# LayerNorm, involution and residual, then LayerNorm and a top-2 expert network

A Trainium2 kernel in raw Bass, and a series of changes to it. Each change is traced through the code, then its result is given.

The kernel walks the image in groups of four rows for two of the four batch entries, with `T = 2 * W` pixels on the partitions, and gives each group a slot of eight steps. Five hand-written queues run the same slots with fixed lags: sync loads and stores, scalar normalises and applies the activations, gpsimd folds products and takes reciprocal roots, vector multiplies, adds and does the gating, and tensor does the matmuls and transposes. The eight PSUM banks are held for the whole kernel, and `misc` is shared by the small transposes and matmuls. Weights and features are split into high and low parts so that float32r matmuls keep precision. Order between queues comes only from named semaphores that count up over the whole run, each wait naming the count it needs.

## The inputs

The reference program's inputs, by name, type and shape:

~~~text
x: float32 [4, 56, 56, 128]
L0_conv_w_reduce: float32 [128, 32]
L0_conv_gamma: float32 [32]
L0_conv_beta: float32 [32]
L0_conv_mean: float32 [32]
L0_conv_var: float32 [32]
L0_conv_w_span: float32 [32, 784]
L0_conv_b_span: float32 [784]
L0_ffn_gate_w: float32 [128, 8]
L0_ffn_gate_b: float32 [8]
L0_ffn_W1: float32 [8, 128, 256]
L0_ffn_b1: float32 [8, 256]
L0_ffn_W2: float32 [8, 256, 128]
L0_ffn_b2: float32 [8, 128]
~~~

## The kernel

This version passes the check below.

~~~python
from contextlib import ExitStack
import concourse.bass as bass
from concourse import mybir
F32 = mybir.dt.float32
F32R = mybir.dt.float32r
U32 = mybir.dt.uint32
ALU = mybir.AluOpType
ACT = mybir.ActivationFunctionType
AX = mybir.AxisListType
def metaformer_kernel(nc, x, w_reduce, gamma, beta, mean, var, w_span, b_span,
                      gate_w, gate_b, W1, b1, W2, b2, out):
    B, H, W, C = x.shape
    CR = w_reduce.shape[1]
    E = gate_w.shape[1]
    HID = W1.shape[2]
    K = 7
    PAD = K // 2
    G = w_span.shape[1] // (K * K)
    CG = C // G
    assert B == 4 and C == 128 and CR == 32 and HID == 2 * 128
    T = 2 * W
    R = 4
    N = R * T
    QN = H // R
    STEPS = 2 * R
    assert STEPS == E
    WP = W + 2 * PAD
    HP = H + 2 * PAD
    JS = [(0, 4), (4, 3)]
    FOLDS = [2, 2]
    ROWC = K * C
    KR = 3 * CR + 2
    LN1_EPS, LN2_EPS, BN_EPS = 1e-6, 1e-5, 1e-3
    LAG_IN, LAG_OUT, LAG_ADD = 13, 14, 15
    def group(q, bo, d):
        return q + (bo + d) // 2, (bo + d) % 2
    def expert_at(q, bo, u, lag):
        d, e = divmod(u - lag, STEPS)
        return (*group(q, bo, d), e)
    def exists(q):
        return not isinstance(q, int) or 0 <= q < QN
    def some(value):
        return not isinstance(value, int) or value > 0
    ctx = ExitStack()
    with ctx:
        def sb(name, shape, dt=F32):
            return ctx.enter_context(nc.sbuf_tensor(name, shape, dt))
        def bank(name):
            return ctx.enter_context(nc.psum_tensor(name, [128, 512], F32))
        def sem(name):
            return ctx.enter_context(nc.semaphore(name))
        ident = sb("ident", [128, 128])
        minus_half = sb("minus_half", [128, R])
        wred3 = sb("wred3", [128, 3 * CR])
        bn_rows = sb("bn_rows", [4, 3 * CR])
        bn_in = sb("bn_in", [3 * CR, 4])
        bn_ve = sb("bn_ve", [3 * CR, 1])
        bn_rs = sb("bn_rs", [3 * CR, 1])
        bn_scale = sb("bn_scale", [3 * CR, 1])
        bn_ms = sb("bn_ms", [3 * CR, 1])
        bn_bias = sb("bn_bias", [3 * CR, 1])
        wk = sb("wk", [KR, K * K * G], F32R)
        wk_lo = sb("wk_lo", [KR, K * K * G], F32R)
        w1_raw = sb("w1_raw", [128, E * HID])
        w1_hi = sb("w1_hi", [128, E * HID], F32R)
        w1_lo = sb("w1_lo", [128, E * HID], F32R)
        b1_t = sb("b1_t", [128, E * 2])
        w2_t = sb("w2_t", [128, E * 2 * C])
        b2_rows = sb("b2_rows", [R * E, R * C])
        gate_raw = sb("gate_raw", [128, E])
        gate_hi = sb("gate_hi", [128, E], F32R)
        gate_lo = sb("gate_lo", [128, E], F32R)
        gate_bias = sb("gate_bias", [128, R * E])
        expert_no = sb("expert_no", [128, R * E])
        x_in = [sb(f"x_in{i}", [128, R * C]) for i in range(2)]
        st1 = sb("st1", [128, R, 6])
        mv1 = [sb(f"{name}1", [128, R, m] if m > 1 else [128, R])
               for name, m in (("both", 3), ("diff", 1), ("var_in", 1), ("sq", 1))]
        ve1 = sb("ve1", [128, R])
        nm1 = sb("nm1", [128, R])
        rs1 = sb("rs1", [128, R])
        nb1 = sb("nb1", [128, R])
        xn = sb("xn", [128, 2 * HP * C])
        stage = [sb(f"stage{i}", [128, R * C]) for i in range(2)]
        xnT = sb("xnT", [128, N])
        r_lin = sb("r_lin", [128, N])
        rT = [sb(f"rT{i}", [KR, R * 2 * WP], F32R) for i in range(2)]
        prod = [sb(f"prod{i}", [128, JS[i % 2][1] * ROWC]) for i in range(4)]
        convT = sb("convT", [128, N])
        x_res = [sb(f"x_res{i}", [128, R * C]) for i in range(2)]
        t_row = sb("t_row", [128, R * C])
        st2 = sb("st2", [128, R, 6])
        mv2 = [sb(f"{name}2", [128, R, m] if m > 1 else [128, R])
               for name, m in (("both", 3), ("diff", 1), ("var_in", 1), ("sq", 1))]
        ve2 = sb("ve2", [128, R])
        nm2 = sb("nm2", [128, R])
        rs2 = sb("rs2", [128, R])
        nb2 = sb("nb2", [128, R])
        tn = sb("tn", [128, R * C])
        tn_hi = [sb(f"tn_hi{i}", [128, N], F32R) for i in range(2)]
        tn_lo = [sb(f"tn_lo{i}", [128, N], F32R) for i in range(2)]
        logits = sb("logits", [128, R * E])
        lmax = sb("lmax", [128, R])
        lshift = sb("lshift", [128, R * E])
        ex = sb("ex", [128, R * E])
        esum = sb("esum", [128, R])
        erec = sb("erec", [128, R])
        top = sb("top", [128, R, 8])
        topi = sb("topi", [128, R, 8], U32)
        eq0 = sb("eq0", [128, R * E])
        eq1 = sb("eq1", [128, R * E])
        eqs = sb("eqs", [128, R * E])
        exk = sb("exk", [128, R * E])
        cw = [sb(f"cw{i}", [128, R * E]) for i in range(2)]
        cwT = sb("cwT", [R * E, T])
        hT = [[sb(f"hT{i}{f}", [128, N]) for f in range(2)] for i in range(2)]
        acc = [sb(f"acc{i}", [128, R * C]) for i in range(2)]
        kg_bank = [bank("kg0"), bank("kg1")]
        conv_bank = bank("conv")
        misc = bank("misc")
        h_bank = [bank("h0"), bank("h1")]
        y_bank = [bank("y0"), bank("y1")]
        feature_in = sem("feature_in")
        bn_rows_in = sem("bn_rows_in")
        bn_turned = sem("bn_turned")
        expert_in_sb = sem("expert_in_sb")
        wk_row_in = sem("wk_row_in")
        x_in_loaded = [sem(f"x_in_loaded{i}") for i in range(2)]
        stage_loaded = [sem(f"stage_loaded{i}") for i in range(2)]
        x_res_loaded = [sem(f"x_res_loaded{i}") for i in range(2)]
        out_stored = [sem(f"out_stored{i}") for i in range(2)]
        pool_const = sem("pool_const")
        bn_step = sem("bn_step")
        bn_pow = sem("bn_pow")
        bn_ready = sem("bn_ready")
        split_step = sem("split_step")
        wk_lo_ready = sem("wk_lo_ready")
        w1_hi_ready = sem("w1_hi_ready")
        experts_split = sem("experts_split")
        ln1_step = sem("ln1_step")
        mv1_ready = sem("mv1_ready")
        pow1_done = sem("pow1_done")
        rstd1_ready = sem("rstd1_ready")
        xn_ready = sem("xn_ready")
        xt_done = sem("xt_done")
        xnT_ready = sem("xnT_ready")
        feat_done = sem("feat_done")
        feat_read = sem("feat_read")
        feat_ready = sem("feat_ready")
        kg_ready = sem("kg_ready")
        prod_done = sem("prod_done")
        fold_step = sem("fold_step")
        folds_done = sem("folds_done")
        conv_done = sem("conv_done")
        convT_ready = sem("convT_ready")
        back_done = sem("back_done")
        t_done = sem("t_done")
        ln2_step = sem("ln2_step")
        mv2_ready = sem("mv2_ready")
        pow2_done = sem("pow2_done")
        rstd2_ready = sem("rstd2_ready")
        tn_ready = sem("tn_ready")
        tnT_done = sem("tnT_done")
        tn_hi_ready = sem("tn_hi_ready")
        tn_lo_ready = sem("tn_lo_ready")
        gate_done = sem("gate_done")
        logits_read = sem("logits_read")
        soft_step = sem("soft_step")
        shift_ready = sem("shift_ready")
        ex_ready = sem("ex_ready")
        cw_ready = sem("cw_ready")
        cwT_done = sem("cwT_done")
        cwT_ready = sem("cwT_ready")
        b2_done = sem("b2_done")
        b2_added = sem("b2_added")
        h_ready = sem("h_ready")
        gelu_done = sem("gelu_done")
        y_done = sem("y_done")
        y_weighed = sem("y_weighed")
        acc_done = sem("acc_done")
        wk_raw = prod[1][0:KR, 0:K * K * G]
        N_FEATURE = 3 + 1 + 1
        N_EXPERT = 3 + 2 + 2 + R
        block = ctx.enter_context(nc.Block())
        def image_rows(dram, row, bo, bi):
            return dram[2 * bo + bi, bass.ds(row, R), :, :].rearrange("h w c -> w h c")
        def half_rows(tile, bi):
            return tile[bi:T:2, :].rearrange("w (h c) -> w h c", c=C)
        def shifted(tile, r, j):
            lo = 2 * (r * WP + 2 * PAD - j)
            return tile[:, lo:lo + T]
        def interior(tile):
            return tile.rearrange("p (r w) -> p r w", w=2 * WP)[:, :, 2 * PAD:2 * PAD + T]
        @block.sync
        def _(sp):
            def at(value):
                return value if isinstance(value, int) else sp.snap(value)
            def load_x(row, bo):
                for bi in range(2):
                    sp.dma_start(half_rows(x_in[bo], bi), image_rows(x, row, bo, bi)).then_inc(x_in_loaded[bo], 16)
            def load_stage(q, bo):
                n = 2 * q + bo
                lo = at((bo * HP + PAD) * C + R * C * q)
                if some(n - 1):
                    sp.wait_ge(xt_done, n - 1)
                sp.dma_start(stage[bo][0:T, :], xn[0:T, bass.ds(lo, R * C)]) \
                    .then_inc(stage_loaded[bo], 16)
            def slot(q, bo):
                ql, bl = group(q, bo, 3)
                qx, bx = group(q, bo, 1)
                if exists(qx):
                    row = at(R * ql)
                    sp.wait_ge(xn_ready, 2 * q + bo + 2)
                if exists(ql):
                    load_x(row, bl)
                if exists(qx):
                    load_stage(qx, bx)
                qp, bp = group(q, bo, -1)
                if exists(qp):
                    n = 2 * qp + bp
                    row = at(R * qp)
                    if some(n - 1):
                        sp.wait_ge(t_done, n - 1)
                    for bi in range(2):
                        sp.dma_start(half_rows(x_res[bp], bi), image_rows(x, row, bp, bi)) \
                            .then_inc(x_res_loaded[bp], 16)
                qo, bo_ = group(q, bo, -2)
                if exists(qo):
                    store(qo, bo_)
            def load_weights():
                sp.dma_start(w1_raw[:, :].rearrange("p (e h) -> p e h", e=E), W1.rearrange("e d h -> d e h")) \
                    .then_inc(expert_in_sb, 16)
                sp.dma_start(gate_raw[:, :], gate_w).then_inc(expert_in_sb, 16)
                sp.dma_start(gate_bias[0:T, :].rearrange("p (r e) -> p r e", e=E),
                             gate_b.partition_broadcast(T).unsqueeze(1).to_broadcast([T, R, E])) \
                    .then_inc(expert_in_sb, 16)
                with nc.allow_non_contiguous_dma(reason="2048 bias values, once"):
                    for f in range(2):
                        sp.dma_start(b1_t[:, f:2 * E:2], b1[:, f * 128:(f + 1) * 128].rearrange("e p -> p e")) \
                            .then_inc(expert_in_sb, 16)
                for f in range(2):
                    sp.dma_start(w2_t[:, :].rearrange("p (e f c) -> p e f c", e=E, f=2)[:, :, f, :],
                                 W2[:, f * 128:(f + 1) * 128, :].rearrange("e p c -> p e c")) \
                        .then_inc(expert_in_sb, 16)
                sp.wait_ge(pool_const, 9)
                for r in range(R):
                    sp.dma_start(b2_rows[r * E:(r + 1) * E, r * C:(r + 1) * C], b2).then_inc(expert_in_sb, 16)
            def store(q, bo):
                row = at(R * q)
                sp.wait_ge(acc_done, E * (2 * q + bo + 1))
                for bi in (1, 0):
                    sp.dma_start(image_rows(out, row, bo, bi), half_rows(acc[bo], bi)).then_inc(out_stored[bo], 16)
            load_x(0, 0)
            for a in range(3):
                sp.dma_start(wk_raw[a * CR:(a + 1) * CR, :], w_span).then_inc(feature_in, 16)
            sp.dma_start(wk_raw[3 * CR:KR, :], b_span.partition_broadcast(2)).then_inc(feature_in, 16)
            sp.dma_start(wred3[:, :].rearrange("p (a d) -> p a d", a=3),
                         w_reduce.unsqueeze(1).to_broadcast([128, 3, CR])).then_inc(feature_in, 16)
            load_x(0, 1)
            sp.wait_ge(xn_ready, 1)
            load_x(R, 0)
            load_stage(0, 0)
            sp.wait_ge(wk_lo_ready, 1)
            sp.dma_start(wk[KR - 1:KR, :].bitcast(F32), wk_lo[KR - 1:KR, :].bitcast(F32)).then_inc(wk_row_in, 16)
            load_weights()
            for q in range(2):
                slot(q, 0)
                slot(q, 1)
            with sp.Fori(2, QN - 2) as q:
                slot(q, 0)
                slot(q, 1)
            for q in range(QN - 2, QN + 1):
                slot(q, 0)
                slot(q, 1)
            for bo in range(2):
                sp.wait_ge(out_stored[bo], 32 * QN)
        @block.gpsimd
        def _(pool):
            pool.memset(ident[:, :], 0.0).then_inc(pool_const, 1)
            pool.memset(minus_half[:, :], -0.5).then_inc(pool_const, 1)
            for i in range(2):
                pool.memset(rT[i][:, :].bitcast(F32), 0.0).then_inc(pool_const, 1)
            pool.memset(b2_rows[:, :], 0.0).then_inc(pool_const, 1)
            for bo in range(2):
                for top_row in (0, PAD + H):
                    lo = (bo * HP + top_row) * C
                    pool.memset(xn[0:T, lo:lo + PAD * C], 0.0).then_inc(pool_const, 1)
            pool.wait_ge(pool_const, 9)
            pool.affine_select(out=ident[:, :], in_=ident[:, :], compare_op=ALU.not_equal, fill=1.0, base=0,
                               pattern=[[-1, 128]], channel_multiplier=1).then_inc(pool_const, 1)
            pool.wait_ge(pool_const, 10)
            for i in range(2):
                pool.memset(rT[i][3 * CR:KR, :].bitcast(F32), 1.0).then_inc(pool_const, 1)
            pool.wait_ge(pool_const, 12)
            for e in range(E):
                pool.memset(expert_no[:, e:R * E:E], float(e)).then_inc(pool_const, 1)
            pool.wait_ge(bn_step, 2)
            nc.gpsimd.tensor_tensor(bn_rs[:, :], bn_ve[:, :], minus_half[0:3 * CR, 0:1], ALU.pow).then_inc(bn_pow, 1)
            def rstd(n, ve, nm, rs, nb, mv_ready, pow_done, ready, used):
                pool.wait_ge(mv_ready, 2 * n + 2)
                if some(n):
                    pool.wait_ge(used, n)
                nc.gpsimd.tensor_tensor(rs[0:T, :], ve[0:T, :], minus_half[0:T, :], ALU.pow).then_inc(pow_done, 1)
                pool.wait_ge(pow_done, n + 1)
                nc.gpsimd.tensor_tensor(nb[0:T, :], nm[0:T, :], rs[0:T, :], ALU.mult).then_inc(ready, 1)
            def rstd1(q, bo):
                rstd(2 * q + bo, ve1, nm1, rs1, nb1, mv1_ready, pow1_done, rstd1_ready, xn_ready)
            def feat_lo(q, bo):
                n = 2 * q + bo
                pool.wait_ge(feat_read, 2 * n + 2)
                inside = interior(rT[bo][2 * CR:3 * CR, :])
                nc.gpsimd.tensor_tensor(inside, r_lin[2 * CR:3 * CR, :].rearrange("p (r w) -> p r w", w=T),
                                        inside.bitcast(F32), ALU.subtract).then_inc(feat_ready, 1)
                pool.wait_ge(feat_ready, n + 1)
            def folds(q, bo, u):
                m = STEPS * (2 * q + bo) + u
                rows = prod[u % 4][0:T, :].rearrange("p (j i) -> p j i", i=ROWC)
                pool.wait_ge(prod_done, m + 1)
                nc.gpsimd.tensor_tensor(rows[:, :, 0:3 * C], rows[:, :, 0:3 * C], rows[:, :, 3 * C:6 * C],
                                        ALU.add).then_inc(fold_step if FOLDS[u % 2] > 1 else folds_done, 1)
                if FOLDS[u % 2] > 1:
                    fm = m + 1 if FOLDS == [2, 2] else STEPS // 2 * (2 * q + bo) + u // 2 + 1
                    pool.wait_ge(fold_step, fm)
                    nc.gpsimd.tensor_tensor(rows[:, :, 0:C], rows[:, :, 0:C], rows[:, :, 6 * C:7 * C],
                                            ALU.add).then_inc(folds_done, 1)
            def slot(q, bo):
                for u in range(STEPS):
                    if exists(q):
                        folds(q, bo, u)
                    qp, bp = group(q, bo, -1)
                    if u == 2 and exists(qp):
                        rstd(2 * qp + bp, ve2, nm2, rs2, nb2, mv2_ready, pow2_done, rstd2_ready, tn_ready)
                    ql, bl = group(q, bo, 3)
                    if u == 3 and exists(ql):
                        rstd1(ql, bl)
                    qx, bx = group(q, bo, 1)
                    if u == 4 and exists(qx):
                        pool.wait_ge(folds_done, STEPS * (2 * q + bo) + u + 1)
                        feat_lo(qx, bx)
            for d in range(3):
                rstd1(*group(0, 0, d))
                if d == 0:
                    pool.wait_ge(rstd1_ready, 1)
                    feat_lo(0, 0)
            for q in range(2):
                slot(q, 0)
                slot(q, 1)
            with pool.Fori(2, QN - 2) as q:
                slot(q, 0)
                slot(q, 1)
            for q in range(QN - 2, QN + 1):
                slot(q, 0)
                slot(q, 1)
        @block.scalar
        def _(act):
            for v, a in enumerate((gamma, beta, mean, var)):
                act.dma_start(bn_rows[v:v + 1, :].rearrange("o (a d) -> o a d", a=3),
                              a.unsqueeze(0).unsqueeze(0).to_broadcast([1, 3, CR])).then_inc(bn_rows_in, 16)
            def apply1(q, bo):
                n = 2 * q + bo
                act.wait_ge(rstd1_ready, n + 1)
                for r in range(R):
                    ins = act.activation(xn[0:T, bass.ds((bo * HP + PAD + r) * C + R * C * q, C)],
                                         x_in[bo][0:T, r * C:(r + 1) * C], ACT.Identity,
                                         bias=nb1[0:T, r:r + 1], scale=rs1[0:T, r:r + 1])
                ins.then_inc(xn_ready, 1)
            def take_xnT(q, bo):
                n = 2 * q + bo
                act.wait_ge(xt_done, n + 1)
                if some(n):
                    act.wait_ge(feat_done, n)
                act.activation(xnT[:, :], misc[:, 0:N], ACT.Copy).then_inc(xnT_ready, 1)
            def features(q, bo):
                n = 2 * q + bo
                act.wait_ge(feat_done, n + 1)
                if some(n - 1):
                    act.wait_ge(kg_ready, STEPS * (n - 1))
                if some(n):
                    act.wait_ge(feat_ready, n)
                act.activation(interior(rT[bo][0:3 * CR, :]),
                               misc[0:3 * CR, 0:N].rearrange("p (r w) -> p r w", w=T),
                               ACT.Relu, bias=bn_bias[:, :], scale=bn_scale[:, :]).then_inc(feat_read, 1)
                act.activation(r_lin[2 * CR:3 * CR, :], misc[2 * CR:3 * CR, 0:N], ACT.Relu,
                               bias=bn_bias[2 * CR:3 * CR, :], scale=bn_scale[2 * CR:3 * CR, :]) \
                    .then_inc(feat_read, 1)
            def take_conv(q, bo):
                n = 2 * q + bo
                act.wait_ge(conv_done, STEPS * (n + 1))
                if some(n):
                    act.wait_ge(back_done, n)
                act.activation(convT[:, :].rearrange("p (r w) -> p r w", w=T),
                               interior(conv_bank[:, 0:R * 2 * WP]), ACT.Copy).then_inc(convT_ready, 1)
            def apply2(q, bo):
                n = 2 * q + bo
                act.wait_ge(rstd2_ready, n + 1)
                if some(n):
                    act.wait_ge(tnT_done, n)
                for r in range(R):
                    ins = act.activation(tn[0:T, r * C:(r + 1) * C], t_row[0:T, r * C:(r + 1) * C], ACT.Identity,
                                         bias=nb2[0:T, r:r + 1], scale=rs2[0:T, r:r + 1])
                ins.then_inc(tn_ready, 1)
            def take_tn_hi(q, bo):
                n = 2 * q + bo
                act.wait_ge(tnT_done, n + 1)
                if some(n - 1):
                    act.wait_ge(h_ready, 2 * E * (n - 1))
                act.activation(tn_hi[bo][:, :], misc[:, 0:N], ACT.Copy).then_inc(tn_hi_ready, 1)
            def exps(q, bo):
                n = 2 * q + bo
                act.wait_ge(shift_ready, n + 1)
                if some(n):
                    act.wait_ge(cw_ready, n)
                act.activation(ex[0:T, :], lshift[0:T, :], ACT.Exp).then_inc(ex_ready, 1)
            def weigh(q, bo, e):
                m = E * (2 * q + bo) + e
                act.wait_ge(y_done, m + 1)
                if e == 0:
                    act.wait_ge(cw_ready, 2 * q + bo + 1)
                for r in range(R):
                    rows = y_bank[e % 2][0:T, r * C:(r + 1) * C]
                    ins = act.activation(rows, rows, ACT.Copy, scale=cw[bo][0:T, r * E + e:r * E + e + 1])
                ins.then_inc(y_weighed, 1)
            def gelus(q, bo, e):
                m = E * (2 * q + bo) + e
                for f in range(2):
                    act.wait_ge(h_ready, 2 * m + f + 1)
                    if some(m - 1):
                        act.wait_ge(y_done, m - 1)
                    act.activation(hT[e % 2][f][:, :], h_bank[f][:, 0:N], ACT.Gelu,
                                   bias=b1_t[:, 2 * e + f:2 * e + f + 1]).then_inc(gelu_done, 1)
            def slot(q, bo):
                for u in range(STEPS):
                    ql, bl = group(q, bo, 3)
                    qx, bx = group(q, bo, 1)
                    qp, bp = group(q, bo, -1)
                    if u == 6 and exists(qp):
                        exps(qp, bp)
                    qe, be, e = expert_at(q, bo, u, LAG_IN)
                    if exists(qe):
                        gelus(qe, be, e)
                    qe, be, e = expert_at(q, bo, u, LAG_ADD)
                    if exists(qe):
                        weigh(qe, be, e)
                    if u == 1 and exists(qx):
                        take_xnT(qx, bx)
                    if u == 1 and exists(qp):
                        take_conv(qp, bp)
                    if u == 3 and exists(qx):
                        features(qx, bx)
                    if u == 3 and exists(qp):
                        apply2(qp, bp)
                    if u == 4 and exists(qp):
                        take_tn_hi(qp, bp)
                    if u == 4 and exists(ql):
                        apply1(ql, bl)
            for d in range(3):
                apply1(*group(0, 0, d))
                if d == 0:
                    take_xnT(0, 0)
                    act.wait_ge(bn_ready, 2)
                    act.wait_ge(pool_const, 20)
                    features(0, 0)
            slot(0, 0)
            act.wait_ge(expert_in_sb, 16 * N_EXPERT)
            act.activation(w1_hi[:, :], w1_raw[:, :], ACT.Copy).then_inc(w1_hi_ready, 1)
            slot(0, 1)
            slot(1, 0)
            slot(1, 1)
            with act.Fori(2, QN - 2) as q:
                slot(q, 0)
                slot(q, 1)
            for q in range(QN - 2, QN + 1):
                slot(q, 0)
                slot(q, 1)
        @block.vector
        def _(dve):
            def moments(n, src, st, both, diff, var_in, sq, ve, nm, eps, step, ready, used):
                for r in range(R):
                    ins = dve.bn_stats(st[0:T, r, :], src[0:T, r * C:(r + 1) * C])
                ins.then_inc(step, 1)
                dve.wait_ge(step, 3 * n + 1)
                nc.vector.tensor_tensor(both[0:T], st[0:T, :, 0:3], st[0:T, :, 3:6], ALU.add)
                nc.vector.tensor_tensor(diff[0:T, :], st[0:T, :, 1], st[0:T, :, 4], ALU.subtract).then_inc(step, 1)
                dve.wait_ge(step, 3 * n + 2)
                if some(n):
                    dve.wait_ge(used, n)
                dve.tensor_scalar(nm[0:T, :], both[0:T, :, 1], -0.5, None, ALU.mult).then_inc(ready, 1)
                dve.tensor_scalar(var_in[0:T, :], both[0:T, :, 2], 1.0 / C, eps, ALU.mult, ALU.add)
                dve.scalar_tensor_tensor(out=sq[0:T, :], in0=diff[0:T, :], scalar=0.25, in1=diff[0:T, :],
                                         op0=ALU.mult, op1=ALU.mult).then_inc(step, 1)
                dve.wait_ge(step, 3 * n + 3)
                nc.vector.tensor_tensor(ve[0:T, :], var_in[0:T, :], sq[0:T, :], ALU.add).then_inc(ready, 1)
            def moments1(q, bo):
                dve.wait_ge(x_in_loaded[bo], 32 * q + 32)
                moments(2 * q + bo, x_in[bo], st1, *mv1, ve1, nm1, LN1_EPS, ln1_step, mv1_ready, rstd1_ready)
            def products(q, bo, u):
                m = STEPS * (2 * q + bo) + u
                r, half = u // 2, u % 2
                jn = JS[half][1]
                if u == 0:
                    qn, _ = group(q, bo, 2)
                    dve.wait_ge(xn_ready, 2 * q + bo + 3 if exists(qn) else 2 * QN)
                dve.wait_ge(kg_ready, m + 1)
                if some(m - 3):
                    dve.wait_ge(conv_done, m - 3)
                xs = xn[0:T, bass.ds((bo * HP + r) * C + R * C * q, ROWC)]
                xs = xs.rearrange("p (a b) -> p a b", b=CG).unsqueeze(1).to_broadcast([T, jn, K * G, CG])
                ks = kg_bank[half][0:T, 0:jn * K * G].rearrange("p (j a) -> p j a", j=jn)
                ks = ks.unsqueeze(3).to_broadcast([T, jn, K * G, CG])
                po = prod[u % 4][0:T, :].rearrange("p (j a b) -> p j a b", j=jn, b=CG)
                nc.vector.tensor_tensor(po, ks, xs, ALU.mult).then_inc(prod_done, 1)
            def add_expert(q, bo, e):
                m = E * (2 * q + bo) + e
                dve.wait_ge(y_weighed, m + 1)
                if e == 0 and some(q):
                    dve.wait_ge(out_stored[bo], 32 * q)
                if e == 0:
                    dve.wait_ge(t_done, 2 * q + bo + 1)
                else:
                    dve.wait_ge(acc_done, m)
                if e == 2:
                    dve.wait_ge(b2_added, 2 * q + bo + 1)
                nc.vector.tensor_tensor(acc[bo][0:T, :], y_bank[e % 2][0:T, :],
                                        (t_row if e == 0 else acc[bo])[0:T, :], ALU.add).then_inc(acc_done, 1)
            def add_b2(q, bo):
                n = 2 * q + bo
                dve.wait_ge(b2_done, n + 1)
                dve.wait_ge(acc_done, E * n + 2)
                nc.vector.tensor_tensor(acc[bo][0:T, :], misc[0:T, 0:R * C], acc[bo][0:T, :], ALU.add) \
                    .then_inc(b2_added, 1)
            def residual(q, bo):
                n = 2 * q + bo
                dve.wait_ge(back_done, n + 1)
                dve.wait_ge(x_res_loaded[bo], 32 * q + 32)
                if some(n):
                    dve.wait_ge(acc_done, E * (n - 1) + 1)
                    dve.wait_ge(tn_ready, n)
                nc.vector.tensor_tensor(t_row[0:T, :], misc[0:T, 0:R * C], x_res[bo][0:T, :], ALU.add) \
                    .then_inc(t_done, 1)
                dve.wait_ge(t_done, n + 1)
                moments(n, t_row, st2, *mv2, ve2, nm2, LN2_EPS, ln2_step, mv2_ready, rstd2_ready)
            def take_tn_lo(q, bo):
                dve.wait_ge(tn_hi_ready, 2 * q + bo + 1)
                nc.vector.tensor_tensor(tn_lo[bo][:, :], misc[:, 0:N], tn_hi[bo][:, :].bitcast(F32), ALU.subtract) \
                    .then_inc(tn_lo_ready, 1)
            def per_row(tile):
                return tile[0:T, :].rearrange("p (r e) -> p r e", e=E)
            def spread(tile):
                return tile.to_broadcast([T, R, E])
            SOFT = 9
            def shift_logits(q, bo):
                n = 2 * q + bo
                dve.wait_ge(gate_done, n + 1)
                nc.vector.tensor_tensor(logits[0:T, :], misc[0:T, 0:R * E], gate_bias[0:T, :], ALU.add) \
                    .then_inc(logits_read, 1)
                dve.wait_ge(logits_read, n + 1)
                dve.tensor_reduce(lmax[0:T, :], per_row(logits), AX.X, ALU.max).then_inc(soft_step, 1)
                dve.wait_ge(soft_step, SOFT * n + 1)
                if some(n):
                    dve.wait_ge(ex_ready, n)
                nc.vector.tensor_tensor(per_row(lshift), per_row(logits), spread(lmax[0:T, :].unsqueeze(2)),
                                        ALU.subtract).then_inc(shift_ready, 1)
            def top2_weights(q, bo):
                n = 2 * q + bo
                dve.wait_ge(ex_ready, n + 1)
                dve.tensor_reduce(esum[0:T, :], per_row(ex), AX.X, ALU.add).then_inc(soft_step, 1)
                for r in range(R):
                    ins = dve.max(top[0:T, r, :], ex[0:T, r * E:(r + 1) * E])
                ins.then_inc(soft_step, 1)
                dve.wait_ge(soft_step, SOFT * n + 3)
                dve.reciprocal(erec[0:T, :], esum[0:T, :]).then_inc(soft_step, 1)
                for r in range(R):
                    ins = dve.max_index(topi[0:T, r, :], top[0:T, r, :], ex[0:T, r * E:(r + 1) * E])
                ins.then_inc(soft_step, 1)
                dve.wait_ge(soft_step, SOFT * n + 5)
                for c, eq in enumerate((eq0, eq1)):
                    nc.vector.tensor_tensor(per_row(eq), per_row(expert_no), spread(topi[0:T, :, c:c + 1]),
                                            ALU.is_equal).then_inc(soft_step, 1)
                dve.wait_ge(soft_step, SOFT * n + 7)
                nc.vector.tensor_tensor(eqs[0:T, :], eq0[0:T, :], eq1[0:T, :], ALU.add).then_inc(soft_step, 1)
                nc.vector.tensor_tensor(per_row(exk), per_row(ex), spread(erec[0:T, :].unsqueeze(2)),
                                        ALU.mult).then_inc(soft_step, 1)
                dve.wait_ge(soft_step, SOFT * n + 9)
                nc.vector.tensor_tensor(cw[bo][0:T, :], exk[0:T, :], eqs[0:T, :], ALU.mult).then_inc(cw_ready, 1)
            def take_cwT(q, bo):
                n = 2 * q + bo
                dve.wait_ge(cwT_done, n + 1)
                if some(n):
                    dve.wait_ge(b2_done, n)
                dve.tensor_copy(cwT[:, :], misc[0:R * E, 0:T]).then_inc(cwT_ready, 1)
            def slot(q, bo):
                for u in range(STEPS):
                    if exists(q):
                        products(q, bo, u)
                    qe, be, e = expert_at(q, bo, u, LAG_ADD)
                    if exists(qe):
                        add_expert(qe, be, e)
                    qg, bg = group(q, bo, -2)
                    if u == 0 and exists(qg):
                        add_b2(qg, bg)
                    qp, bp = group(q, bo, -1)
                    ql, bl = group(q, bo, 3)
                    if u == 3 and exists(ql):
                        moments1(ql, bl)
                    if not exists(qp):
                        continue
                    if u == 2:
                        residual(qp, bp)
                    if u == 4:
                        take_tn_lo(qp, bp)
                    if u == 5:
                        shift_logits(qp, bp)
                    if u == 6:
                        top2_weights(qp, bp)
                    if u == 7:
                        take_cwT(qp, bp)
            moments1(0, 0)
            dve.wait_ge(bn_turned, 1)
            dve.tensor_copy(bn_in[:, :], kg_bank[1][0:3 * CR, 0:4]).then_inc(bn_step, 1)
            dve.wait_ge(bn_step, 1)
            dve.tensor_scalar(bn_ve[:, :], bn_in[:, 3:4], BN_EPS, None, ALU.add).then_inc(bn_step, 1)
            dve.wait_ge(feature_in, 16 * N_FEATURE)
            wk_order = wk_raw.rearrange("p (g i j) -> p j i g", g=G, i=K)
            for j in range(K):
                dve.tensor_copy(wk[:, j * K * G:(j + 1) * K * G].rearrange("p (i g) -> p i g", g=G),
                                wk_order[:, j, :, :]).then_inc(split_step, 1)
            dve.wait_ge(split_step, K)
            for j in range(K):
                part = slice(j * K * G, (j + 1) * K * G)
                ins = nc.vector.tensor_tensor(wk_lo[:, part].rearrange("p (i g) -> p i g", g=G), wk_order[:, j, :, :],
                                              wk[:, part].bitcast(F32).rearrange("p (i g) -> p i g", g=G),
                                              ALU.subtract)
            ins.then_inc(wk_lo_ready, 1)
            dve.wait_ge(wk_lo_ready, 1)
            dve.tensor_copy(wk[CR:2 * CR, :], wk_lo[CR:2 * CR, :].bitcast(F32)).then_inc(split_step, 1)
            dve.wait_ge(bn_pow, 1)
            nc.vector.tensor_tensor(bn_scale[:, :], bn_rs[:, :], bn_in[:, 0:1], ALU.mult).then_inc(bn_ready, 1)
            dve.wait_ge(bn_ready, 1)
            nc.vector.tensor_tensor(bn_ms[:, :], bn_scale[:, :], bn_in[:, 2:3], ALU.mult).then_inc(bn_step, 1)
            dve.wait_ge(bn_step, 3)
            nc.vector.tensor_tensor(bn_bias[:, :], bn_in[:, 1:2], bn_ms[:, :], ALU.subtract).then_inc(bn_ready, 1)
            moments1(0, 1)
            moments1(1, 0)
            dve.wait_ge(split_step, K + 1)
            dve.wait_ge(pool_const, 20)
            slot(0, 0)
            dve.wait_ge(expert_in_sb, 16 * N_EXPERT)
            dve.tensor_copy(gate_hi[:, :], gate_raw[:, :]).then_inc(split_step, 1)
            dve.wait_ge(w1_hi_ready, 1)
            nc.vector.tensor_tensor(w1_lo[:, :], w1_raw[:, :], w1_hi[:, :].bitcast(F32), ALU.subtract) \
                .then_inc(experts_split, 1)
            dve.wait_ge(split_step, K + 2)
            nc.vector.tensor_tensor(gate_lo[:, :], gate_raw[:, :], gate_hi[:, :].bitcast(F32), ALU.subtract) \
                .then_inc(experts_split, 1)
            slot(0, 1)
            slot(1, 0)
            slot(1, 1)
            with dve.Fori(2, QN - 2) as q:
                slot(q, 0)
                slot(q, 1)
            for q in range(QN - 2, QN + 1):
                slot(q, 0)
                slot(q, 1)
        @block.tensor
        def _(pe):
            ident_row = ident[0:T, 0:T]
            def transpose_in(q, bo):
                n = 2 * q + bo
                pe.wait_ge(stage_loaded[bo], 16 * q + 16)
                if some(n):
                    pe.wait_ge(feat_read, 2 * n)
                if some(n - 2):
                    pe.wait_ge(b2_added, n - 2)
                for r in range(R):
                    mm = pe.transpose(misc[:, r * T:(r + 1) * T], stage[bo][0:T, r * C:(r + 1) * C], ident_row)
                mm.then_inc(xt_done, 1)
            def reduce_channels(q, bo):
                n = 2 * q + bo
                pe.wait_ge(xnT_ready, n + 1)
                if some(n - 1):
                    pe.wait_ge(t_done, n - 1)
                pe.matmul(misc[0:3 * CR, 0:N], wred3[:, :], xnT[:, :], start=True, stop=True) \
                    .then_inc(feat_done, 1)
            def kernels(q, bo, u):
                m = STEPS * (2 * q + bo) + u
                r, half = u // 2, u % 2
                if u == 0:
                    pe.wait_ge(feat_ready, 2 * q + bo + 1)
                if some(m - 1):
                    pe.wait_ge(prod_done, m - 1)
                j0, jn = JS[half]
                for j in range(j0, j0 + jn):
                    mm = pe.matmul(kg_bank[half][0:T, (j - j0) * K * G:(j - j0 + 1) * K * G],
                                   shifted(rT[bo], r, j), wk[:, j * K * G:(j + 1) * K * G],
                                   start=True, stop=True)
                mm.then_inc(kg_ready, 1)
            def gather_taps(q, bo, u):
                m = STEPS * (2 * q + bo) + u
                r, half = u // 2, u % 2
                pe.wait_ge(folds_done, m + 1)
                if u == 0 and some(2 * q + bo):
                    pe.wait_ge(convT_ready, 2 * q + bo)
                j0, jn = JS[half]
                kept = [0, 1, 2] if FOLDS[half] > 1 else [0, 1, 2, 6]
                for j in range(j0, j0 + jn):
                    for i in kept:
                        at = (j - j0) * ROWC + i * C
                        mm = pe.matmul(shifted(conv_bank, r, j), prod[u % 4][0:T, at:at + C],
                                       ident_row, is_transpose=True,
                                       start=(u == 0 and j == j0 and i == 0),
                                       stop=(u == STEPS - 1 and j == K - 1 and i == kept[-1]),
                                       skip_group_check=True)
                mm.then_inc(conv_done, 1)
            def transpose_back(q, bo):
                n = 2 * q + bo
                qx, _ = group(q, bo, 2)
                pe.wait_ge(convT_ready, n + 1)
                if exists(qx):
                    pe.wait_ge(xnT_ready, n + 3)
                else:
                    pe.wait_ge(b2_added, n)
                for r in range(R):
                    mm = pe.transpose(misc[0:T, r * C:(r + 1) * C], convT[:, r * T:(r + 1) * T], ident[:, :])
                mm.then_inc(back_done, 1)
            def transpose_tn(q, bo):
                n = 2 * q + bo
                qx, _ = group(q, bo, 2)
                pe.wait_ge(tn_ready, n + 1)
                if exists(qx):
                    pe.wait_ge(feat_read, 2 * n + 6)
                for r in range(R):
                    mm = pe.transpose(misc[:, r * T:(r + 1) * T], tn[0:T, r * C:(r + 1) * C], ident_row)
                mm.then_inc(tnT_done, 1)
            def gate(q, bo):
                pe.wait_ge(tn_lo_ready, 2 * q + bo + 1)
                for r in range(R):
                    at = slice(r * T, (r + 1) * T)
                    to = misc[0:T, r * E:(r + 1) * E]
                    pe.matmul(to, tn_hi[bo][:, at], gate_hi[:, :], start=True, stop=False)
                    pe.matmul(to, tn_hi[bo][:, at], gate_lo[:, :], start=False, stop=False)
                    mm = pe.matmul(to, tn_lo[bo][:, at], gate_hi[:, :], start=False, stop=True)
                mm.then_inc(gate_done, 1)
            def transpose_cw(q, bo):
                n = 2 * q + bo
                pe.wait_ge(cw_ready, n + 1)
                pe.wait_ge(logits_read, n + 1)
                pe.transpose(misc[0:R * E, 0:T], cw[bo][0:T, :], ident_row).then_inc(cwT_done, 1)
            def expert_bias(q, bo):
                pe.wait_ge(cwT_ready, 2 * q + bo + 1)
                for r in range(R):
                    mm = pe.matmul(misc[0:T, r * C:(r + 1) * C], cwT[:, :], b2_rows[:, r * C:(r + 1) * C],
                                   start=True, stop=True)
                mm.then_inc(b2_done, 1)
            def expert_in(q, bo, e):
                m = E * (2 * q + bo) + e
                if e == 0:
                    pe.wait_ge(tn_lo_ready, 2 * q + bo + 1)
                for f in range(2):
                    if some(m):
                        pe.wait_ge(gelu_done, 2 * m - 1 + f)
                    at = slice(e * HID + f * 128, e * HID + (f + 1) * 128)
                    to = h_bank[f][:, 0:N]
                    pe.matmul(to, w1_hi[:, at], tn_hi[bo][:, :], start=True, stop=False)
                    pe.matmul(to, w1_hi[:, at], tn_lo[bo][:, :], start=False, stop=False)
                    pe.matmul(to, w1_lo[:, at], tn_hi[bo][:, :], start=False, stop=True).then_inc(h_ready, 1)
            def expert_out(q, bo, e):
                m = E * (2 * q + bo) + e
                pe.wait_ge(gelu_done, 2 * m + 2)
                if some(m - 1):
                    pe.wait_ge(acc_done, m - 1)
                for r in range(R):
                    for f in range(2):
                        mm = pe.matmul(y_bank[e % 2][0:T, r * C:(r + 1) * C], hT[e % 2][f][:, r * T:(r + 1) * T],
                                       w2_t[:, (2 * e + f) * C:(2 * e + f + 1) * C], start=(f == 0), stop=(f == 1))
                mm.then_inc(y_done, 1)
            def slot(q, bo):
                qx, bx = group(q, bo, 1)
                qp, bp = group(q, bo, -1)
                qg, bg = group(q, bo, -2)
                for u in range(STEPS):
                    qk, bk = (q, bo) if u < STEPS - 1 else (qx, bx)
                    if exists(qk):
                        kernels(qk, bk, (u + 1) % STEPS)
                    qe, be, e = expert_at(q, bo, u, LAG_IN)
                    if exists(qe):
                        expert_in(qe, be, e)
                    if u == 0 and exists(qg):
                        expert_bias(qg, bg)
                    if u == 1 and exists(qx):
                        transpose_in(qx, bx)
                    if u == 2 and exists(qp):
                        transpose_back(qp, bp)
                    if u == 3 and exists(qx):
                        reduce_channels(qx, bx)
                    if u == 4 and exists(qp):
                        transpose_tn(qp, bp)
                    if u == 5 and exists(qp):
                        gate(qp, bp)
                    if u == 7 and exists(qp):
                        transpose_cw(qp, bp)
                    qc, bc = (qp, bp) if u < 2 else (q, bo)
                    if exists(qc):
                        gather_taps(qc, bc, (u - 2) % STEPS)
                    qe, be, e = expert_at(q, bo, u, LAG_OUT)
                    if exists(qe):
                        expert_out(qe, be, e)
            pe.wait_ge(pool_const, 20)
            pe.wait_ge(bn_rows_in, 16 * 4)
            pe.transpose(kg_bank[1][0:3 * CR, 0:4], bn_rows[:, :], ident[0:4, 0:4]).then_inc(bn_turned, 1)
            transpose_in(0, 0)
            pe.wait_ge(feature_in, 16 * N_FEATURE)
            reduce_channels(0, 0)
            pe.wait_ge(split_step, K + 1)
            pe.wait_ge(wk_row_in, 16)
            kernels(0, 0, 0)
            slot(0, 0)
            pe.wait_ge(expert_in_sb, 16 * N_EXPERT)
            pe.wait_ge(experts_split, 2)
            slot(0, 1)
            slot(1, 0)
            slot(1, 1)
            with pe.Fori(2, QN - 2) as q:
                slot(q, 0)
                slot(q, 1)
            for q in range(QN - 2, QN + 1):
                slot(q, 0)
                slot(q, 1)
_INS = ['x', 'L0_conv_w_reduce', 'L0_conv_gamma', 'L0_conv_beta', 'L0_conv_mean', 'L0_conv_var', 'L0_conv_w_span',
        'L0_conv_b_span', 'L0_ffn_gate_w', 'L0_ffn_gate_b', 'L0_ffn_W1', 'L0_ffn_b1', 'L0_ffn_W2', 'L0_ffn_b2']
_OUTS = [((4, 56, 56, 128), 'float32')]
def kernel(**inputs):
    import numpy as _np
    import concourse.bacc as _bacc
    from concourse import mybir as _mybir
    from concourse.bass_utils import run_bass_kernel_spmd as _run
    nc = _bacc.Bacc("TRN2", target_bir_lowering=False, num_devices=1)
    arrays, args = {}, []
    for name in _INS:
        a = _np.ascontiguousarray(inputs[name])
        arrays[f"in_{name}_dram"] = a
        args.append(nc.dram_tensor(f"in_{name}_dram", a.shape, _mybir.dt.from_np(a.dtype), kind="ExternalInput").ap())
    for i, (shape, dtype) in enumerate(_OUTS):
        dt = _mybir.dt.from_np(_np.dtype(dtype))
        args.append(nc.dram_tensor(f"out_{i}_dram", shape, dt, kind="ExternalOutput").ap())
    metaformer_kernel(nc, *args)
    r = _run(nc, [arrays], core_ids=[0])
    got = tuple(r.results[0][f"out_{i}_dram"] for i in range(len(_OUTS)))
    return got[0]
~~~

## The check

Each version is built for the chip and then run in the instruction-level simulator with its race detector on. The run must end, and the outputs must be finite and agree with the reference within bounds. A version can fail by a data race (a PSUM bank conflict among them), a semaphore race, a deadlock, NaN or inf, wrong values, a read of memory that it has not written, or a refusal by the build. The simulator fills memory that was never written with NaN and refuses most reads of bytes that still belong to an earlier tile.

## Change 1, to the kernel above

~~~diff
--- before.py
+++ after.py
@@ -294,7 +294,7 @@
             pool.wait_ge(pool_const, 12)
             for e in range(E):
                 pool.memset(expert_no[:, e:R * E:E], float(e)).then_inc(pool_const, 1)
-            pool.wait_ge(bn_step, 2)
+            pool.wait_ge(bn_step, 1)
             nc.gpsimd.tensor_tensor(bn_rs[:, :], bn_ve[:, :], minus_half[0:3 * CR, 0:1], ALU.pow).then_inc(bn_pow, 1)
             def rstd(n, ve, nm, rs, nb, mv_ready, pow_done, ready, used):
                 pool.wait_ge(mv_ready, 2 * n + 2)
@@ -354,8 +354,9 @@
         @block.scalar
         def _(act):
             for v, a in enumerate((gamma, beta, mean, var)):
-                act.dma_start(bn_rows[v:v + 1, :].rearrange("o (a d) -> o a d", a=3),
-                              a.unsqueeze(0).unsqueeze(0).to_broadcast([1, 3, CR])).then_inc(bn_rows_in, 16)
+                act.dma_start(bn_in[:, v:v + 1].rearrange("(a p) n -> a p n", a=3),
+                              a.rearrange("(p a) -> p a", a=1).unsqueeze(0).to_broadcast([3, CR, 1])) \
+                    .then_inc(feature_in, 16)
             def apply1(q, bo):
                 n = 2 * q + bo
                 act.wait_ge(rstd1_ready, n + 1)
~~~

The change loads the four batch-norm vectors straight into `bn_in`, counted on `feature_in` instead of `bn_rows_in`, and lowers the pool queue's `bn_step` wait to 1. Two things are to be checked: whether `bn_step` at 1 implies that `bn_ve` is written, and whether every semaphore count awaited before the transpose of `bn_rows` is still reached, with `bn_rows` filled.

`bn_step` reaches 1 by the `tensor_copy` into `bn_in` and 2 by the `tensor_scalar` that writes `bn_ve`. At 1, the pool queue's `pow` could read `bn_ve` unwritten. The tensor queue still waits for `bn_rows_in` at `16 * 4`, and no line raises it or fills `bn_rows` any more, so `bn_turned` could not come and the vector queue would stop too. Both are faults of a run.

What decides is the new destination. `bn_in` is an SBUF tensor of 96 partitions, and `bn_in[:, v:v + 1].rearrange("(a p) n -> a p n", a=3)` splits that partition axis into axes of 3 and 32. The Trainium skill ("DMA: Bandwidth & Descriptors") says that a DMA's SBUF side takes its partition from dim 0 only. Other SBUF views here, such as `"p (a d) -> p a d"` on `wred3`, leave the partition axis whole.

In raw Bass the build rejects a `rearrange` that splits the partition axis of an on-chip tensor. This happens while the scalar block is assembled, before any wait can run.

Verdict: the build refuses it.

Result: the version was refused by the build.

~~~text
AssertionError: Cannot rearrange SBTensorHandle or PSumTensorHandle across different partitions
  line 846, in kernel: metaformer_kernel(nc, *args)
  line 354, in metaformer_kernel: @block.scalar
  line 357, in _: act.dma_start(bn_in[:, v:v + 1].rearrange("(a p) n -> a p n", a=3),
~~~

## Change 2, to the kernel above

~~~diff
--- before.py
+++ after.py
@@ -262,7 +262,6 @@
             load_stage(0, 0)
             sp.wait_ge(wk_lo_ready, 1)
             sp.dma_start(wk[KR - 1:KR, :].bitcast(F32), wk_lo[KR - 1:KR, :].bitcast(F32)).then_inc(wk_row_in, 16)
-            load_weights()
             for q in range(2):
                 slot(q, 0)
                 slot(q, 1)
@@ -272,6 +271,7 @@
             for q in range(QN - 2, QN + 1):
                 slot(q, 0)
                 slot(q, 1)
+            store(QN - 1, 1)
             for bo in range(2):
                 sp.wait_ge(out_stored[bo], 32 * QN)
         @block.gpsimd
@@ -294,7 +294,7 @@
             pool.wait_ge(pool_const, 12)
             for e in range(E):
                 pool.memset(expert_no[:, e:R * E:E], float(e)).then_inc(pool_const, 1)
-            pool.wait_ge(bn_step, 2)
+            pool.wait_ge(bn_step, 1)
             nc.gpsimd.tensor_tensor(bn_rs[:, :], bn_ve[:, :], minus_half[0:3 * CR, 0:1], ALU.pow).then_inc(bn_pow, 1)
             def rstd(n, ve, nm, rs, nb, mv_ready, pow_done, ready, used):
                 pool.wait_ge(mv_ready, 2 * n + 2)
~~~

The change removes the `load_weights()` call, adds a final `store(QN - 1, 1)` on the sync queue, and lowers the pool queue's `bn_step` wait from 2 to 1. Two things are to be checked: whether `bn_step` at 1 implies that `bn_ve` has been written, and whether `expert_in_sb` reaches `16 * N_EXPERT` with the expert buffers filled.

On the vector queue the `tensor_copy` into `bn_in` raises `bn_step` to 1, and the `tensor_scalar` that writes `bn_ve` raises it to 2. That `tensor_scalar` itself stands behind `dve.wait_ge(bn_step, 1)`. The pool queue's `pow` reads `bn_ve` and now waits for the same 1. One increment releases the writer on one engine and the reader on another, and the pool queue's earlier waits are all on `pool_const`. The read of `bn_ve` is a data race.

`N_EXPERT` is 3 + 2 + 2 + 4 = 11, so the waits ask for 176. Every increment of `expert_in_sb` stands inside `load_weights`, which no line calls now; the count stays 0 and the expert buffers stay unloaded. The scalar, vector and tensor queues would all stop there.

They come to that wait only after `slot(0, 0)`, and the vector queue enters that slot after `dve.wait_ge(bn_pow, 1)`, which the `pow` raises. The race on `bn_ve` therefore comes before the deadlock.

Verdict: it fails with a data race.

Result: the version failed with a data race.

~~~text
RaceCondition: Single-core race (core 0)
READ(bn_ve) without proper synchronization with prior op WRITE(bn_ve) which is DVE instruction #12, but this READ is only synchronized with DVE instructions through #11.
Prior Instruction I-2280 : DVE TensorScalarPtr wait:S[bn_step]>=1 out=[dt.float32@bn_ve_set:[[1, 96], [1, 1]]] in=[dt.float32@bn_in_set+3:[[4, 96], [1, 1]], 0.001] op0=AluOpType.add reverse0=False op1=AluOpType.bypass reverse1=False apply_transpose=False is_tensor_scalar_addr=False is_scalar_tensor_tensor=False is_tensor_tensor_scan=False negate_second_output=False  update:S[bn_step]++1
Current Instruction I-299 :  PL TensorTensor wait:S[bn_step]>=1 out=[dt.float32@bn_rs_set:[[1, 96], [1, 1]]] in=[dt.float32@bn_ve_set:[[1, 96], [1, 1]], dt.float32@minus_half_set:[[4, 96], [1, 1]]] op=AluOpType.pow  update:S[bn_pow]++1
~~~

## Change 3, to the kernel above

~~~diff
--- before.py
+++ after.py
@@ -251,8 +251,8 @@
                 for bi in (1, 0):
                     sp.dma_start(image_rows(out, row, bo, bi), half_rows(acc[bo], bi)).then_inc(out_stored[bo], 16)
             load_x(0, 0)
-            for a in range(3):
-                sp.dma_start(wk_raw[a * CR:(a + 1) * CR, :], w_span).then_inc(feature_in, 16)
+            sp.dma_start(wk_raw[0:3 * CR, :].rearrange("(a p) n -> a p n", a=3),
+                         w_span.unsqueeze(0).to_broadcast([3, CR, K * K * G])).then_inc(feature_in, 16)
             sp.dma_start(wk_raw[3 * CR:KR, :], b_span.partition_broadcast(2)).then_inc(feature_in, 16)
             sp.dma_start(wred3[:, :].rearrange("p (a d) -> p a d", a=3),
                          w_reduce.unsqueeze(1).to_broadcast([128, 3, CR])).then_inc(feature_in, 16)
~~~

The change replaces the three loads of `w_span` into `wk_raw` with one broadcast load through a three-dimensional view of the same rows. Two things are to be checked: whether the view `(a p) n -> a p n` puts each copy on its intended partitions of `wk_raw`, and whether the increments of `feature_in` add up to the `16 * N_FEATURE` that its waits require.

`wk_raw` is `prod[1][0:KR, 0:K * K * G]`, so its first axis is the partition axis of an SBUF tensor. The new destination, `wk_raw[0:3 * CR, :].rearrange("(a p) n -> a p n", a=3)`, splits 96 partitions into an axis of 3 and an axis of 32, and the second axis would have to step from partition to partition. The Trainium skill ("DMA: Bandwidth & Descriptors") says that a DMA takes the SBUF partition from dim 0 only.

The view therefore cannot place the three copies, and in raw Bass the build rejects a `rearrange` that splits an on-chip tensor's partition axis. The other SBUF views in the sync block, such as `"w (h c) -> w h c"`, split only the free axis.

`N_FEATURE` is still 3 + 1 + 1 = 5, so `feature_in` is awaited at 80. The sync queue now raises it by 16 for `w_span`, for `b_span` and for `w_reduce`, 48 in all, and the vector and tensor queues would wait for ever. That is a fault of a run, and the refusal comes while the sync block is assembled.

Verdict: the build refuses it.

Result: the version was refused by the build.

~~~text
AssertionError: Cannot rearrange SBTensorHandle or PSumTensorHandle across different partitions
  line 845, in kernel: metaformer_kernel(nc, *args)
  line 194, in metaformer_kernel: @block.sync
  line 254, in _: sp.dma_start(wk_raw[0:3 * CR, :].rearrange("(a p) n -> a p n", a=3),
~~~
